# A change to a kernel

A Trainium2 kernel in raw Bass. Each change is traced through the code before it is run; then its result is given, and at the end why.

## The inputs

From the reference program:

~~~python
kernel_name = 'mk_metaformer_d1_conv_nhwc768_r2_e43b19'
~~~

The reference program's inputs, by name, type and shape:

~~~text
x: float32 [4, 32, 32, 384]
L0_conv_in_proj_w: float32 [384, 384]
L0_conv_conv_w: float32 [192, 1, 3, 3]
L0_conv_conv_b: float32 [192]
L0_conv_x_proj_w: float32 [4, 56, 192]
L0_conv_dt_projs_w: float32 [4, 192, 24]
L0_conv_dt_projs_b: float32 [4, 192]
L0_conv_A_logs: float32 [768, 16]
L0_conv_Ds: float32 [768]
L0_conv_out_norm_g: float32 [192]
L0_conv_out_norm_b: float32 [192]
L0_conv_out_proj_w: float32 [384, 192]
L0_ffn_Wg: float32 [8, 384]
L0_ffn_bg: float32 [8]
L0_ffn_W1: float32 [8, 469, 384]
L0_ffn_W2: float32 [8, 469, 384]
L0_ffn_W3: float32 [8, 384, 469]
~~~

## The kernel

This version passes the check below. Parts that the changes do not touch are left out, as marked.

~~~python
from contextlib import ExitStack
import concourse.bass as bass
from concourse import mybir
F32 = mybir.dt.float32
BF16 = mybir.dt.bfloat16
I32 = mybir.dt.int32
U32 = mybir.dt.uint32
ALU = mybir.AluOpType
ACT = mybir.ActivationFunctionType
AX_X = mybir.AxisListType.X
P = 128
NB, HH, WW, DM = 4, 32, 32, 384
L = HH * WW
DI, NS, R, ND = 192, 16, 24, 4
PAIRS = NB // 2
CG = 3
KC = DM // P
TT = L // P
HALF = 512
NE, F = 8, 469
# ... lines 21 to 26 left out
KORDER = (0, 2, 1, 3)
PREP = (2, 3, 0, 1)
ROW = DM + 3
MEAN, RSTD, NUM = DM, DM + 1, DM + 2
MAX_LOG = 80.5
F_LAST = F - (FC - 1) * P
def build(nc, x, w_in, conv_w, conv_b, w_xd, w_dt, bias_row, a_log, d_skip, ln_g, ln_b, w_out,
          w_gate, b_gate, w1, w2, w3, sel, ident_d, half_ones, tri_d, out):
    ctx = ExitStack()
    with ctx:
# ... lines 37 to 40 left out
        def sems(*ns):
            return [sem(n) for n in ns]
# ... lines 43 to 46 left out
        ident = sb("ident", [P, P])
# ... lines 48 to 51 left out
        one = sb("one", [P, 1])
        small = sb("small", [P, 16, 6])
        mv = sb("mv", [P, 16, 2])
        rstd = sb("rstd", [P, 16])
        gate = sb("gate", [P, TILES, NE])
        wg = sb("wg", [P, KC, NE])
# ... lines 58 to 60 left out
        ARENA = 51700
        arena = sb("arena", [P, ARENA])
# ... lines 63 to 68 left out
        GL = CG * L
        g3 = lambda ap: ap.rearrange("p (j l) -> p j l", j=CG)
        X = [carve(GL) for _ in range(U)]
        dA = [carve(GL) for _ in range(2)]
        delta, du = [None] * 2, [None] * 2
# ... lines 74 to 76 left out
        post_at = top[0]
# ... lines 78 to 86 left out
        wout = carve(CG * DM).rearrange("p (j m) -> p j m", j=CG)
# ... lines 88 to 90 left out
        dsk = carve(ND * CG).rearrange("p (k j) -> p k j", k=ND)
# ... lines 92 to 94 left out
        X3, dA3, delta3, du3 = ([g3(t) for t in ts_] for ts_ in (X, dA, delta, du))
        xc3, y3 = g3(xc), g3(y)
        xin = [X[b].rearrange("p (t c) -> p t c", t=TT) for b in range(2)]
        xnT = [dA[b].rearrange("p (k l) -> p k l", k=KC) for b in range(2)]
        padf = arena[:, 2 * GL:2 * GL + CG * PW * PW]
        pad = padf.rearrange("p (j h w) -> p j h w", j=CG, h=PW)
        acc3 = delta3[0]
        win = du[0][:, 0:KC * DM].rearrange("p (k m) -> p k m", k=KC)
        zs = arena[:, 10 * GL:11 * GL]
        zs3 = g3(zs)
# ... lines 105 to 110 stand in the diff
                 for i in range(2)]
        wxd = y[:, 0:CG * ND * P].rearrange("p (k j m) -> p k j m", k=ND, j=CG)
# ... lines 113 to 119 stand in the diff
        z2 = xc
        tn = [arena[:, xc_at + i * DM:xc_at + (i + 1) * DM] for i in range(4)]
        tnT = [arena[:, xc_at + (4 + i) * DM:xc_at + (5 + i) * DM].rearrange("p (k m) -> p k m", k=KC)
               for i in range(2)]
        top[0] = 0
        W1 = carve(KC * NE * F).rearrange("p (k n) -> p k n", k=KC)
        W2 = carve(KC * NE * F).rearrange("p (k n) -> p k n", k=KC)
        W3 = carve(FC * NE * DM).rearrange("p (k n) -> p k n", k=FC)
        assert top[0] <= post_at
        top[0] = trow0_at
        trow0f = carve(2 * TT * ROW)
        trow0 = trow0f.rearrange("p (t c) -> p t c", t=2 * TT)
        top[0] = max(top[0], late_at)
        iota_n = carve(NT)
        rev = carve(NE)
        hot = carve(TILES * NE).rearrange("p (t e) -> p t e", t=TILES)
# ... lines 136 to 140 left out
        base = carve(NE)
# ... lines 142 to 146 left out
        xn = [carve(DM) for _ in range(2)]
        xsT = [carve(KC * P).rearrange("p (k m) -> p k m", k=KC) for _ in range(2)]
        act1 = [carve(F) for _ in range(2)]
        hid = [carve(F) for _ in range(2)]
        hidT = [carve(FC * P).rearrange("p (k m) -> p k m", k=FC) for _ in range(2)]
        yo = [carve(DM) for _ in range(2)]
        pad_row = sb("pad_row", [P, ROW])
        gap = sb("gap", [P, 4])
        psum = ctx.enter_context(nc.psum_tensor("psum", [P, 8, HALF], F32))
        bank = [psum[:, i, :] for i in range(8)]
        Y3 = psum[:, 0:6, :].rearrange("p (j h) n -> p j (h n)", j=CG)
        V3 = [psum[:, 2 + 2 * j:4 + 2 * j, :].rearrange("p h n -> p (h n)") for j in range(CG)]
        s_const, s_consts2, s_padrow, s_setup, s_vset, s_alog = sems(
            "const_loaded", "late_const_loaded", "pad_row_ready", "setup_done", "dve_setup", "a_log_clamped")
        s_x = sems("x_loaded_0", "x_loaded_1")
# ... lines 162 to 170 stand in the diff
        s_bcps, s_bc, s_dA, s_dbu, s_scan, s_hc, s_xfree = sems(
            "bc_in_psum", "bc_ready", "dA_ready", "dbu_ready", "scan_done", "hc_ready", "x_slot_free")
        s_yrow, s_skip, s_ysum, s_mean, s_yc, s_sq, s_var2, s_std2, s_yn, s_yg, s_zld, s_yz = sems(
            "y_row_taken", "skip_added", "y_summed", "mean_in_psum", "yc_ready", "sq_ready", "var_in_psum",
            "std2_ready", "yn_ready", "yg_ready", "z_loaded", "yz_ready")
        s_xr = sems("x_again_0", "x_again_1")
        s_ops, s_t, s_tv, s_ts, s_cols, s_num, s_tn, s_tTps, s_tT, s_gps, s_gate, s_tst = sems(
            "out_in_psum", "t_ready", "t_var_ready", "t_std_ready", "row_columns", "row_numbers", "tn_ready",
            "tnT_in_psum", "tnT_ready", "gate_in_psum", "gate_ready", "t_stored")
        s_vch, s_ach, s_gch = sems("dve_chain", "act_chain", "pool_chain")
        s_wl, s_t0, s_hot, s_cum, s_slot, s_scat, s_zf = sems(
# ... lines 182 to 184 left out
        s_yst = sems("y_tile_stored_0", "y_tile_stored_1")
        s_gap, s_xnn, s_eTps, s_eT, s_h, s_sil, s_hid, s_hTps, s_hT, s_yps, s_yo = sems(
            "gap_written", "tile_normed", "xsT_in_psum", "xsT_ready", "hidden_in_psum", "silu_ready", "hidden_ready",
# ... lines 188 to 193 stand in the diff
        @block.sync
        def _(sp):
            def load_x(p):
# ... lines 197 to 200 left out
            sp.dma_start(ident[:, :], ident_d).then_inc(s_const, 16)
            sp.dma_start(xin[1], x[1].rearrange("(t q) c -> q t c", q=P)).then_inc(s_x[1], 16)
            sp.dma_start(win, w_in).then_inc(s_win, 16)
            for dst, src in ((mean_w[:, :], half_ones), (tri[:, :], tri_d), (selw[0:96], sel), (A, a_log),
                             (cw, conv_w), (cb, conv_b), (brow, bias_row), (dsk, d_skip), (lng, ln_g),
                             (lnb, ln_b), (wout, w_out), (wg[:, :, :], w_gate),
                             (bg[:, :], b_gate.partition_broadcast(P))):
                sp.dma_start(dst, src).then_inc(s_const, 16)
            for p in range(PAIRS):
                if p:
                    sp.wait_ge(s_ops, 16 * p)
                sp.dma_start(wxd, w_xd).then_inc(s_wprep, 16)
                sp.dma_start(wdt[0:64], w_dt).then_inc(s_wprep, 16)
                sp.wait_ge(s_z, 6 * (p + 1))
                if p:
                    sp.wait_ge(s_zld, 16 * p)
                    sp.wait_ge(s_tst, 16)
                sp.dma_start(z_dram, zs).then_inc(s_zst, 16)
                def store_steps(i):
                    sp.wait_ge(s_du, ND * p + i + 1)
                    sp.dma_start(step_dram[i, 0], delta[i]).then_inc(s_stepst[i], 16)
                    sp.dma_start(step_dram[i, 1], du[i]).then_inc(s_stepst[i], 16)
                for i, kk in enumerate(PREP):
                    sp.wait_ge(s_split, ND * p + i + 1)
                    for r, part in enumerate(parts[i % 2]):
# ... lines 226 to 229 left out
                for i in range(2):
                    sp.wait_ge(s_scan, (ND * p + i + 1) * SN + C_SCAN)
                    sp.wait_ge(s_stepst[i], 32 * (p + 1))
                    sp.dma_start(delta[i], step_dram[i, 0]).then_inc(s_steps[i], 16)
# ... lines 234 to 253 stand in the diff
            sp.dma_start(trow0f, t_dram).then_inc(s_t0, 16)
            for k in range(KC):
                sp.dma_start(W2[:, k, :], w2[k]).then_inc(s_wl, 16)
# ... lines 257 to 259 left out
            def load_rows(n, slot_):
                sp.dma_start(xs[slot_], sorted_in[bass.ds(n * P, P), :]).then_inc(s_xs[slot_], 16)
# ... lines 262 to 268 left out
        def _(g):
            g.memset(pad_row[:, 0:NUM], 0.0).then_inc(s_gch, 1)
            g.iota(pad_row[:, NUM:NUM + 1].bitcast(I32), [[0, 1]], base=TOK, channel_multiplier=0).then_inc(s_gch, 1)
# ... lines 272 to 278 left out
                g.dma_start(sorted_in[n * P:(n + 1) * P, :], pad_row[:, :]).then_inc(s_zf, 16)
            for p in range(PAIRS):
                if p:
# ... lines 282 to 287 stand in the diff
                    c = ND * p + kk
                    with g.Fori(0, NS // U) as i:
                        for u in range(U):
                            n = i * U + u
                            g.wait_ge(s_bc, n * 4 + (c * 4 * NS + 4 + C_BC))
                            for j in range(CG):
# ... lines 294 to 302 stand in the diff
                    g.tensor_tensor(y3[:, j, :], y3[:, j, :], g3(z2)[:, j, :], ALU.mult).then_inc(s_yz, 1)
            g.iota(iota_n, [[1, NT]], base=0, channel_multiplier=0, allow_small_or_imprecise_dtypes=True)\
             .then_inc(s_gch, 1)
            g.iota(rev, [[-1, NE]], base=NE, channel_multiplier=0, allow_small_or_imprecise_dtypes=True)\
# ... lines 307 to 313 stand in the diff
            g.wait_ge(s_t0, 16)
            for t in range(2 * TT):
                g.indirect_dma_start(sorted_in, bass.IndirectOffsetOnAxis(slot_u[:, t:t + 1], 0),
                                     trow0[:, t, :], None).then_inc(s_scat, 16)
            def store_rows(n, slot_):
                g.wait_ge(s_gap, n + 1)
                g.wait_ge(s_yo, n + 1)
                g.tensor_tensor(gap[:, slot_:slot_ + 1], one[:, :], one[:, :], ALU.mult).then_inc(s_gap, 1)
                g.indirect_dma_start(out, bass.IndirectOffsetOnAxis(xs[slot_][:, NUM:NUM + 1].bitcast(U32), 0),
# ... lines 323 to 330 left out
        def _(a):
            count = [0]
            def own(ins):
                count[0] += 1
                ins.then_inc(s_ach, 1)
                a.wait_ge(s_ach, count[0])
            a.sem_inc(s_bc, C_BC)
            for p in range(PAIRS):
                a.wait_ge(s_var, p + 1)
                a.activation(rstd[:, :], rstd[:, :], ACT.Sqrt).then_inc(s_std, 1)
# ... lines 341 to 347 left out
                for q in range(6):
                    a.wait_ge(s_proj, p * 12 + 6 + q + 1)
                    j, h = q // 2, q % 2
                    a.activation(zs3[:, j, h * HALF:(h + 1) * HALF], bank[2 + q], ACT.Silu).then_inc(s_z, 1)
                if p:
                    a.wait_ge(s_gps, 16 * p)
                for j in range(CG):
                    a.wait_ge(s_conv, p * CG + j + 1)
                    a.activation(xcT3[:, j, :].rearrange("p (w h) -> p w h", w=WW),
                                 acc3[:, j, :].rearrange("p (h w) -> p w h", w=WW), ACT.Silu).then_inc(s_xc, 1)
                for j in range(CG):
                    a.activation(xc3[:, j, :], acc3[:, j, :], ACT.Silu).then_inc(s_xc, 1)
                a.preload_act_table_set("natural_log_exp_and_others")
                if p == 0:
                    a.wait_ge(s_alog, 1)
# ... lines 363 to 371 stand in the diff
                        a.wait_ge(s_stack[par], 96 * (2 * p + 1))
                    for h in range(2):
                        cs = slice(h * HALF, (h + 1) * HALF)
# ... lines 375 to 393 stand in the diff
                    a.wait_ge(s_hc, n * CG + (c * SN + CG - U * CG + C_HC))
                    for h in range(2):
                        for q, dst in enumerate((Bs[u], Cs[u])):
                            a.wait_ge(s_bcps, n * 4 + (c * 4 * NS + 2 * h + q + 1))
                            a.activation(dst[:, h * HALF:(h + 1) * HALF], bank[6 + q], ACT.Copy).then_inc(s_bc, 1)
                def exps(kk, n, u):
                    c = ND * p + kk
                    for j in range(CG):
                        a.wait_ge(s_scan, n * CG + (c * SN + j + 1 - 2 * CG + C_SCAN))
                        a.activation(dA3[u % 2][:, j, :], delta3[steps_of(kk)][:, j, :], ACT.Exp,
                                     scale=A[:, KORDER[kk], j, n:n + 1] if isinstance(n, int)
                                     else A[:, KORDER[kk], j, bass.ds(n, 1)]).then_inc(s_dA, 1)
                a.wait_ge(s_zst, 16 * (p + 1))
                a.wait_ge(s_du, ND * (p + 1))
                a.wait_ge(s_stack[0], 192 * (p + 1))
                a.wait_ge(s_stack[1], 192 * (p + 1))
                copies(0, 0, 0)
                for kk in range(ND):
                    if kk >= 2:
# ... lines 413 to 419 stand in the diff
                        copies(kk, u + 1, (u + 1) % U)
                    with a.Fori(1, NS // U - 1) as i:
                        for u in range(U):
                            exps(kk, i * U + u, u)
                            copies(kk, i * U + u + 1, (u + 1) % U)
                    for u in range(U):
                        n = NS - U + u
                        exps(kk, n, u)
                        if n + 1 < NS:
                            copies(kk, n + 1, (u + 1) % U)
                        elif kk + 1 < ND:
                            copies(kk + 1, 0, 0)
                for h in range(2):
                    cs = slice(h * HALF, (h + 1) * HALF)
                    a.wait_ge(s_yc, 2 * p + h + 1)
                    a.activation(sq3[:, :, cs], y3[:, :, cs], ACT.Square).then_inc(s_sq, 1)
                for h in range(2):
                    a.wait_ge(s_var2, 2 * p + h + 1)
                    a.activation(std[:, h * HALF:(h + 1) * HALF], bank[2 + h], ACT.Sqrt, bias=eps5[:, :])\
                     .then_inc(s_std2, 1)
                for j in range(CG):
# ... lines 441 to 462 stand in the diff
            a.preload_act_table(ACT.Silu)
            with a.Fori(0, NT // 2 - 1) as i:
                for u in range(2):
# ... lines 466 to 471 left out
        def _(v):
            count = [0]
            def own(ins):
                count[0] += 1
                ins.then_inc(s_vch, 1)
                v.wait_ge(s_vch, count[0])
            v.memset(eps5[:, :], 1e-5)
            v.memset(one[:, :], 1.0).then_inc(s_vset, 1)
            v.sem_inc(s_dbu, C_DBU)
            v.sem_inc(s_scan, C_SCAN)
            v.sem_inc(s_xfree, C_X)
            for p in range(PAIRS):
# ... lines 484 to 491 left out
                v.tensor_scalar(rstd[:, :], mv[:, :, 1], 1e-6, None, ALU.add).then_inc(s_var, 1)
                v.wait_ge(s_std, p + 1)
                own(v.reciprocal(rstd[:, :], rstd[:, :]))
                for b in range(2):
                    for t in range(TT):
                        q = b * TT + t
                        v.tensor_scalar(xin[b][:, t, :], xin[b][:, t, :], mv[:, q, 0:1], rstd[:, q:q + 1],
                                        ALU.subtract, ALU.mult).then_inc(s_xn, 1)
# ... lines 500 to 505 left out
                for q in range(6):
                    j, h = q // 2, q % 2
                    v.wait_ge(s_proj, p * 12 + q + 1)
                    v.tensor_copy(pad[:, j, 1 + 16 * h:17 + 16 * h, 1:1 + WW],
                                  bank[2 + q].rearrange("p (h w) -> p h w", w=WW)).then_inc(s_xh, 1)
                v.wait_ge(s_xh, p * 6 + 6)
                for t in range(9):
                    dy, dx = t // 3, t % 3
                    for j in range(CG):
                        src = pad[:, j, dy:dy + HH, dx:dx + WW]
                        dst = acc3[:, j, :].rearrange("p (h w) -> p h w", w=WW)
                        if t == 0:
                            ins = v.tensor_scalar(dst, src, cw[:, j, 0:1], cb[:, j:j + 1], ALU.mult, ALU.add)
                        else:
                            ins = v.scalar_tensor_tensor(dst, src, cw[:, j, t:t + 1], dst, ALU.mult, ALU.add)
                        if t == 8:
                            ins.then_inc(s_conv, 1)
# ... lines 523 to 531 stand in the diff
                    if i >= 2:
                        v.wait_ge(s_stack[par], 96 * (2 * p + 1))
                    own(v.tensor_tensor(res[lo], xd[par][lo], hi, ALU.subtract))
# ... lines 535 to 549 stand in the diff
                    c = ND * p + kk
                    if kk < 2:
                        v.wait_ge(s_du, ND * (p + 1))
                    else:
                        v.wait_ge(s_steps[kk - 2], 32 * (p + 1))
                    step = -1 if KORDER[kk] >= 2 else 1
                    with v.Fori(0, NS // U) as i:
                        for u in range(U):
                            n = i * U + u
                            v.wait_ge(s_bc, n * 4 + (c * 4 * NS + 3 + C_BC))
                            v.wait_ge(s_xfree, n + (c * NS + 1 - U + C_X))
                            v.tensor_tensor(X3[u], du3[steps_of(kk)], Bs[u][:, None, :].to_broadcast([P, CG, L]),
                                            ALU.mult).then_inc(s_dbu, 1)
                            v.wait_ge(s_dbu, n + (c * NS + 1 + C_DBU))
# ... lines 564 to 569 left out
                for j in range(CG):
                    ins = v.scalar_tensor_tensor(y3[:, j, :], xc3[:, j, :], dsk[:, 0, j:j + 1], y3[:, j, :],
# ... lines 572 to 574 left out
                v.wait_ge(s_xfree, ND * NS * (p + 1) + C_X)
                for j in range(CG):
                    v.tensor_tensor(y3[:, j, :].rearrange("p (h w) -> p h w", w=WW),
                                    Y3[:, j, :].rearrange("p (w h) -> p h w", w=WW),
                                    y3[:, j, :].rearrange("p (h w) -> p h w", w=WW), ALU.add).then_inc(s_ysum, 1)
                for h in range(2):
                    cs = slice(h * HALF, (h + 1) * HALF)
                    v.wait_ge(s_mean, 2 * p + 2)
                    v.tensor_tensor(y3[:, :, cs], y3[:, :, cs],
                                    bank[h][:, None, :].to_broadcast([P, CG, HALF]), ALU.subtract)\
                     .then_inc(s_yc, 1)
                v.wait_ge(s_std2, 2 * p + 2)
                own(v.reciprocal(std, std))
# ... lines 588 to 618 stand in the diff
                                bg[:, None, :].to_broadcast([P, 2 * TT, NE]), ALU.add).then_inc(s_gate, 1)
            v.wait_ge(s_gate, PAIRS)
            v.wait_ge(s_gch, 4)
            E3 = [P, TILES, NE]
            bc = lambda ap: ap[:, None, :].to_broadcast(E3)
            own(v.tensor_reduce(best, gate[:, :, :], AX_X, ALU.max))
            own(v.tensor_tensor(hot, gate[:, :, :], best[:, :, None].to_broadcast(E3), ALU.is_equal))
            own(v.tensor_tensor(hot, hot, bc(rev), ALU.mult))
            own(v.tensor_reduce(best, hot, AX_X, ALU.max))
            v.tensor_tensor(hot, bc(rev), best[:, :, None].to_broadcast(E3), ALU.is_equal).then_inc(s_hot, 1)
            v.wait_ge(s_cum, 2)
            inside = bank[3][:, 0:TILES * NE].rearrange("p (t e) -> p t e", e=NE)
            totals = bank[4][:, 0:TILES * NE].rearrange("p (t e) -> p t e", e=NE)
            for e in range(NE):
                ins = v.tensor_tensor_scan(pre[:, :, e], ones[:, 0:TILES], totals[:, :, e], 0.0, ALU.mult, ALU.add)
# ... lines 634 to 644 left out
            own(v.tensor_tensor(pre, pre, hot, ALU.mult))
            own(v.tensor_reduce(slot, pre, AX_X, ALU.add))
            v.tensor_copy(slot_u[:, :], slot).then_inc(s_slot, 1)
            own(v.tensor_tensor(cmp, iota_n[:, :, None].to_broadcast([P, NT, NE]),
                                ends[:, None, :].to_broadcast([P, NT, NE]), ALU.is_ge))
            own(v.tensor_reduce(ef, cmp, AX_X, ALU.add))
            own(v.tensor_scalar(ef, ef, float(NE - 1), None, ALU.min))
            v.tensor_copy(expert_i[:, :], ef).then_inc(s_slot, 1)
            v.wait_ge(s_scat, 16 * TILES)
            def norm(n, k, f):
                v.wait_ge(s_xs[k], f * 16 + 16)
                if not (isinstance(n, int) and n < 2):
                    v.wait_ge(s_eTps, n - 1)
                v.tensor_scalar(xn[k % 2], xs[k][:, 0:DM], xs[k][:, MEAN:MEAN + 1], xs[k][:, RSTD:RSTD + 1],
                                ALU.subtract, ALU.mult).then_inc(s_xnn, 1)
# ... lines 660 to 665 stand in the diff
                v.wait_ge(s_hTps, n + 1)
                v.tensor_copy(hidT[u][:, 0:FC - 1, :],
                              bank[5][:, 0:(FC - 1) * P].rearrange("p (k m) -> p k m", k=FC - 1)).then_inc(s_hT, 1)
                v.tensor_copy(hidT[u][0:F_LAST, FC - 1, :], bank[5][0:F_LAST, (FC - 1) * P:FC * P])\
                 .then_inc(s_hT, 1)
            def y_out(n, k, stored):
                u = k % 2
                v.wait_ge(s_yps, n + 1)
                if stored is not None:
                    v.wait_ge(s_yst[u], stored * 16)
                v.tensor_tensor(yo[u], bank[6 + u][:, 0:DM], xs[k][:, 0:DM], ALU.add).then_inc(s_yo, 1)
# ... lines 677 to 697 left out
        def _(pe):
# ... lines 699 to 701 left out
            for p in range(PAIRS):
                if p:
                    pe.wait_ge(s_tT, 16 * p)
                for b in range(2):
                    for k in range(KC):
                        for h in range(2):
                            q = (b * KC + k) * 2 + h
                            pe.wait_ge(s_xn, p * 16 + b * TT + 4 * h + 4)
                            if q >= 2:
                                pe.wait_ge(s_xT, p * 12 + q - 1)
                            for t in range(4):
                                ins = pe.transpose(bank[q % 2][:, t * P:(t + 1) * P],
                                                   xin[b][:, h * 4 + t, k * P:(k + 1) * P], ident[:, :])
# ... lines 715 to 719 left out
                for g in range(12):
# ... lines 721 to 723 left out
                    for b in range(2):
                        for k in range(KC):
                            ins = pe.matmul(bank[2 + g % 6][64 * b:64 * b + 64, :],
                                            win[:, k, j * 64:(j + 1) * 64],
# ... lines 728 to 753 stand in the diff
                    c = ND * p + kk
                    for h in range(2):
                        for q, st in enumerate((stackB[kk], stackC[kk])):
                            pe.wait_ge(s_bc, n * 4 + (c * 4 * NS + 2 * h + q - 1 + C_BC))
                            lhs = selw[0:96, n, :] if isinstance(n, int) else \
                                selw[0:96, bass.ds(n, 1), :].rearrange("k o m -> k (o m)")
                            pe.matmul(bank[6 + q], lhs, st[0:96, h * HALF:(h + 1) * HALF],
                                      start=True, stop=True).then_inc(s_bcps, 1)
                def sums(kk, n, u, last=False):
                    c = ND * p + kk
                    for j in range(CG):
                        pe.wait_ge(s_hc, n * CG + (c * SN + j + 1 + C_HC))
                        for h in range(2):
                            ins = pe.matmul(Y3[:, j, h * HALF:(h + 1) * HALF], ident[:, :],
                                            X3[u][:, j, h * HALF:(h + 1) * HALF], start=False, stop=last,
                                            skip_group_check=True)
                    ins.then_inc(s_xfree, 1)
# ... lines 771 to 776 left out
                pe.wait_ge(s_vread, CG * ND * (p + 1))
                pe.wait_ge(s_hi, 2 * ND * (p + 1))
# ... lines 779 to 781 left out
                spread(0, 0)
                spread(0, 1)
                for kk in range(ND):
# ... lines 785 to 787 left out
                    with pe.Fori(0, NS // U - 1) as i:
                        for u in range(U):
                            spread(kk, i * U + u + 2)
                            sums(kk, i * U + u, u)
                    for u in range(U):
# ... lines 793 to 803 stand in the diff
                        ins = pe.matmul(bank[h], mean_w[:, :], y3[:, j, h * HALF:(h + 1) * HALF],
                                        start=(j == 0), stop=(j == CG - 1))
                    ins.then_inc(s_mean, 1)
                for h in range(2):
                    pe.wait_ge(s_sq, 2 * p + h + 1)
                    for j in range(CG):
# ... lines 810 to 840 stand in the diff
            pe.matmul(bank[4][:, 0:TILES * NE], ones[:, :], hotf, start=True, stop=True).then_inc(s_cum, 1)
            pe.wait_ge(s_slot, 2)
            pe.wait_ge(s_scat, 16 * TILES)
            pe.wait_ge(s_wl, 16 * (2 * KC + FC))
            expert_reg = [pe.alloc_register("expert_even"), pe.alloc_register("expert_odd")]
            def fetch_expert(n, u):
                at = expert_i[0:1, n:n + 1] if isinstance(n, int) else expert_i[0:1, bass.ds(n, 1)]
                pe.reg_load(expert_reg[u], at)
            def expert(u):
                return pe.snap(expert_reg[u], min_val=0, max_val=NE - 1)
            def rows_T(n, u):
                pe.wait_ge(s_xnn, n + 1)
                if not (isinstance(n, int) and n == 0):
                    pe.wait_ge(s_eT, n)
# ... lines 855 to 868 stand in the diff
                if not (isinstance(n, int) and n == 0):
                    pe.wait_ge(s_hT, n * 2)
                for k in range(FC):
                    m = P if k < FC - 1 else F_LAST
                    ins = pe.transpose(bank[5][0:m, k * P:(k + 1) * P], hid[u][:, k * P:k * P + m], ident[:, :])
                ins.then_inc(s_hTps, 1)
            def down(n, u, e):
                pe.wait_ge(s_hT, n * 2 + 2)
                if not (isinstance(n, int) and n < 2):
                    pe.wait_ge(s_yo, n - 1)
                for k in range(FC):
                    m = P if k < FC - 1 else F_LAST
                    ins = pe.matmul(bank[6 + u][:, 0:DM], hidT[u][0:m, k, :], W3[0:m, k, bass.ds(e * DM, DM)],
                                    start=(k == 0), stop=(k == FC - 1))
# ... lines 883 to 899 stand in the diff
            with pe.Fori(0, (NT - 4) // 2) as i:
                tile_step(i * 2 + 3, 1)
                tile_step(i * 2 + 4, 0)
            tile_step(NT - 1, 1, more=False)
            hidden_T(NT - 1, 1)
            down(NT - 1, 1, expert(1))
def kernel(**inputs):
# ... lines 907 to 920 left out
    for k in range(ND):
        for j in range(CG):
            for b in range(2):
                rows = slice(64 * b, 64 * b + 64)
# ... lines 925 to 969 left out
~~~

## The check

Each version is built for the chip and then run in the instruction-level simulator with its race detector on. The run must end, and the outputs must be finite and agree with the reference within bounds. A version can fail by a data race, a semaphore race, a deadlock, NaN or inf, wrong values, a read of memory that it has not written, or a refusal by the build. The simulator fills memory that was never written with NaN and refuses most reads of bytes that still belong to an earlier tile.

## Change 1, to the kernel above

~~~diff
--- before.py
+++ after.py
@@ -105,6 +105,7 @@
         xcT, xcT3 = X[0], X3[0]
         E = [X[1], X[2]]
         one_e = X[3]
+        ln_e = arena[:, post_at:post_at + GL]
         xd = [dA[0][:, 0:L], dA[0][:, L:2 * L]]
         res = dA[0][:, 2 * L:3 * L]
         parts = [[dA[1][:, (3 * i + r) * (L // 2):(3 * i + r + 1) * (L // 2)].bitcast(BF16) for r in range(3)]
@@ -113,7 +114,8 @@
         wdt = y[:, CG * ND * P:2 * CG * ND * P].rearrange("p (k j m) -> p k j m", k=ND, j=CG)
         top[0] = post_at
         trow = carve(2 * TT * ROW).rearrange("p (t c) -> p t c", t=2 * TT)
-        sq = trow.rearrange("p t c -> p (t c)")[:, TT * ROW:TT * ROW + GL]
+        row_of = trow.rearrange("p (t b) c -> p t b c", b=2)
+        sq = du[1]
         sq3 = g3(sq)
         std = carve(L)
         trow0_at = top[0]
@@ -162,9 +164,9 @@
         s_var, s_std, s_xn, s_xTps, s_xT, s_win, s_proj, s_xh, s_z, s_zst, s_pad, s_conv, s_xc = sems(
             "var_ready", "std_ready", "xn_ready", "xT_in_psum", "xT_ready", "win_loaded", "proj_in_psum",
             "xh_ready", "z_ready", "z_stored", "pad_cleared", "conv_done", "xc_ready")
-        s_wprep, s_xdps, s_xd, s_hi, s_split, s_vps, s_e, s_ln, s_u, s_vread, s_delta, s_du = sems(
-            "prep_weights", "xd_in_psum", "xd_ready", "hi_ready", "split_ready", "dt_in_psum", "exp_ready",
-            "ln_ready", "one_plus_e_ready", "dt_read", "delta_ready", "du_ready")
+        s_wprep, s_xdps, s_xd, s_hi, s_split, s_vps, s_abs, s_e, s_ln, s_u, s_vread, s_relu, s_delta, s_du = sems(
+            "prep_weights", "xd_in_psum", "xd_ready", "hi_ready", "split_ready", "dt_in_psum", "abs_ready",
+            "exp_ready", "ln_ready", "one_plus_e_ready", "dt_read", "relu_ready", "delta_ready", "du_ready")
         s_stack = sems("stack_loaded_0", "stack_loaded_1")
         s_stepst = sems("step_stored_0", "step_stored_1")
         s_steps = sems("step_loaded_0", "step_loaded_1")
@@ -188,6 +190,7 @@
             "hiddenT_in_psum", "hiddenT_ready", "y_tile_in_psum", "y_tile_ready")
         C_BC, C_DBU, C_SCAN, C_HC, C_X = 2, U, 2 * CG, U * CG, U
         N_CONST = 17
+        GROUPS = 2 * TT // 4
         SN = CG * NS
         steps_of = lambda kk: kk % 2
         block = ctx.enter_context(nc.Block())
@@ -234,20 +237,20 @@
                     sp.dma_start(du[i], step_dram[i, 1]).then_inc(s_steps[i], 16)
                 sp.wait_ge(s_xfree, ND * NS * (p + 1) + C_X)
                 def x_again(b):
-                    sp.dma_start(trow[:, b * TT:(b + 1) * TT, 0:DM],
+                    sp.dma_start(row_of[:, :, b, 0:DM],
                                  x[2 * p + b].rearrange("(t q) c -> q t c", q=P)).then_inc(s_xr[b], 16)
                 x_again(0)
+                x_again(1)
                 sp.wait_ge(s_skip, p + 1)
                 sp.wait_ge(s_zst, 16 * (p + 1))
                 sp.dma_start(z2, z_dram).then_inc(s_zld, 16)
                 if p + 1 < PAIRS:
                     load_x(p + 1)
-                sp.wait_ge(s_var2, 2 * (p + 1))
-                x_again(1)
                 if p + 1 < PAIRS:
-                    sp.wait_ge(s_cols, p + 1)
+                    sp.wait_ge(s_cols, GROUPS * (p + 1))
                     sp.wait_ge(s_num, p + 1)
                     sp.dma_start(t_dram, trow.rearrange("q t c -> q (t c)")).then_inc(s_tst, 16)
+            sp.wait_ge(s_var2, 2 * PAIRS)
             for k in range(KC):
                 sp.dma_start(W1[:, k, :], w1[k]).then_inc(s_wl, 16)
             sp.wait_ge(s_gps, 16 * PAIRS)
@@ -282,6 +285,9 @@
                     g.memset(padf, 0.0).then_inc(s_pad, 1)
                 for i, kk in enumerate(PREP):
                     c = ND * p + i
+                    g.wait_ge(s_relu, c + 1)
+                    g.wait_ge(s_ln, c + 1)
+                    g.tensor_tensor(delta[i % 2], delta[i % 2], ln_e, ALU.add).then_inc(s_delta, 1)
                     g.wait_ge(s_delta, c + 1)
                     g.tensor_tensor(du[i % 2], delta[i % 2], xc if kk < 2 else xcT, ALU.mult).then_inc(s_du, 1)
                 for kk in range(ND):
@@ -294,9 +300,9 @@
                                 g.wait_ge(s_scan, n * CG + (c * SN + j + 1 + C_SCAN))
                                 g.tensor_tensor(X3[u][:, j, :], X3[u][:, j, :], Cs[u], ALU.mult)\
                                  .then_inc(s_hc, 1)
-                g.wait_ge(s_var2, 2 * (p + 1))
-                g.iota(trow[:, :, NUM].bitcast(I32), [[P, 2 * TT]], base=p * 2 * L, channel_multiplier=1)\
-                 .then_inc(s_num, 1)
+                g.wait_ge(s_xfree, ND * NS * (p + 1) + C_X)
+                g.iota(row_of[:, :, :, NUM].bitcast(I32), [[P, TT], [L, 2]], base=p * 2 * L,
+                       channel_multiplier=1).then_inc(s_num, 1)
                 g.wait_ge(s_zld, 16 * (p + 1))
                 for j in range(CG):
                     g.wait_ge(s_yg, CG * p + j + 1)
@@ -307,7 +313,7 @@
              .then_inc(s_gch, 1)
             g.wait_ge(s_zf, 16 * NT)
             g.wait_ge(s_slot, 1)
-            g.wait_ge(s_cols, PAIRS)
+            g.wait_ge(s_cols, GROUPS * PAIRS)
             for t in range(2 * TT, TILES):
                 g.indirect_dma_start(sorted_in, bass.IndirectOffsetOnAxis(slot_u[:, t:t + 1], 0),
                                      trow[:, t - 2 * TT, :], None).then_inc(s_scat, 16)
@@ -363,9 +369,8 @@
                     own(a.activation(A, A, ACT.Exp))
                     own(a.mul(A, A, -1.0))
                 a.wait_ge(s_xc, 6 * (p + 1))
-                for i, kk in enumerate(PREP):
-                    c = ND * p + i
-                    par = i % 2
+                def xd_out(i):
+                    c, par = ND * p + i, i % 2
                     if i >= 2:
                         a.wait_ge(s_vps, 3 * (c - 1))
                         a.wait_ge(s_split, c - 1)
@@ -375,19 +380,26 @@
                         a.wait_ge(s_xdps, 2 * c + h + 1)
                         a.activation(xd[par][:, cs], bank[h], ACT.Identity, bias=brow).then_inc(s_xd, 1)
                         a.activation(parts[par][0][64:128, cs], bank[h][64:128, :], ACT.Copy).then_inc(s_hi, 1)
+                xd_out(0)
+                if p:
+                    a.wait_ge(s_tst, 16)
+                for i in range(ND):
+                    c, par = ND * p + i, i % 2
                     if i >= 2:
-                        a.wait_ge(s_delta, c - 1)
-                        a.wait_ge(s_stepst[par], 32 * (p + 1))
+                        a.wait_ge(s_relu, c - 1)
                     for j in range(CG):
                         a.wait_ge(s_vps, 3 * c + j + 1)
-                        ins = a.activation(g3(E[par])[:, j, :], V3[j], ACT.Abs)
-                    own(ins)
+                        a.activation(g3(E[par])[:, j, :], V3[j], ACT.Abs).then_inc(s_abs, 1)
+                    if i + 1 < ND:
+                        xd_out(i + 1)
+                    a.wait_ge(s_abs, CG * (c + 1))
                     a.activation(E[par], E[par], ACT.Exp, scale=-1.0).then_inc(s_e, 1)
                     a.wait_ge(s_e, c + 1)
                     if i:
+                        a.wait_ge(s_relu, c)
                         a.wait_ge(s_delta, c)
                     a.activation(one_e, E[par], ACT.Identity, bias=one[:, :]).then_inc(s_u, 1)
-                    a.activation(delta[par], E[par], ACT.Ln, bias=one[:, :]).then_inc(s_ln, 1)
+                    a.activation(ln_e, E[par], ACT.Ln, bias=one[:, :]).then_inc(s_ln, 1)
                 def copies(kk, n, u):
                     c = ND * p + kk
                     a.wait_ge(s_dbu, n + (c * NS + 1 - U + C_DBU))
@@ -413,7 +425,7 @@
                         a.wait_ge(s_steps[kk - 2], 32 * (p + 1))
                     for u in range(U):
                         exps(kk, u, u)
-                        if kk == 2 and u == 0:
+                        if kk == 2 and u == 1:
                             a.wait_ge(s_xfree, (ND * p + 2) * NS + C_X)
                             for j in range(CG):
                                 a.activation(y3[:, j, :], Y3[:, j, :], ACT.Copy).then_inc(s_yrow, 1)
@@ -441,22 +453,25 @@
                     a.wait_ge(s_yn, CG * p + j + 1)
                     a.activation(y3[:, j, :], y3[:, j, :], ACT.Identity, bias=lnb[:, j:j + 1],
                                  scale=lng[:, j:j + 1]).then_inc(s_yg, 1)
-                a.wait_ge(s_tv, p + 1)
-                a.activation(rstd[:, :], rstd[:, :], ACT.Sqrt).then_inc(s_ts, 1)
-                for q in range(2 * TT):
-                    n = 16 * p + q
-                    a.wait_ge(s_tTps, n + 1)
-                    if q >= 2:
-                        a.wait_ge(s_gps, n - 1)
-                    a.activation(tnT[q % 2], bank[q % 2][:, 0:KC * P].rearrange("p (k m) -> p k m", k=KC),
-                                 ACT.Copy).then_inc(s_tT, 1)
+                for g in range(GROUPS + 1):
+                    if g < GROUPS:
+                        a.wait_ge(s_tv, GROUPS * p + g + 1)
+                        a.activation(rstd[:, 4 * g:4 * g + 4], rstd[:, 4 * g:4 * g + 4], ACT.Sqrt).then_inc(s_ts, 1)
+                    if g:
+                        for q in range(4 * g - 4, 4 * g):
+                            n = 16 * p + q
+                            a.wait_ge(s_tTps, n + 1)
+                            if q >= 2:
+                                a.wait_ge(s_gps, n - 1)
+                            a.activation(tnT[q % 2], bank[q % 2][:, 0:KC * P].rearrange("p (k m) -> p k m", k=KC),
+                                         ACT.Copy).then_inc(s_tT, 1)
             a.wait_ge(s_scat, 16 * TILES)
             def xsT_out(n, u):
                 a.wait_ge(s_eTps, n + 1)
                 a.activation(xsT[u], bank[0][:, 0:KC * P].rearrange("p (k m) -> p k m", k=KC), ACT.Copy)\
                  .then_inc(s_eT, 1)
             def silu(n, u):
-                a.wait_ge(s_h, n + 1)
+                a.wait_ge(s_h, n * 2 + 1)
                 a.activation(act1[u], bank[1 + u][:, 0:F], ACT.Silu).then_inc(s_sil, 1)
             xsT_out(0, 0)
             xsT_out(1, 1)
@@ -523,9 +538,8 @@
                     if t < 8:
                         own(ins)
                 lo = slice(64, 128)
-                for i, kk in enumerate(PREP):
-                    c = ND * p + i
-                    par = i % 2
+                def split(i):
+                    c, par = ND * p + i, i % 2
                     hi, mid, low = (t[lo] for t in parts[par])
                     v.wait_ge(s_xd, 2 * c + 2)
                     v.wait_ge(s_hi, 2 * c + 2)
@@ -535,15 +549,21 @@
                     own(v.tensor_copy(mid, res[lo]))
                     own(v.tensor_tensor(res[lo], res[lo], mid, ALU.subtract))
                     v.tensor_copy(low, res[lo]).then_inc(s_split, 1)
+                split(0)
+                v.wait_ge(s_xc, 6 * (p + 1))
+                for i in range(ND):
+                    c, par = ND * p + i, i % 2
+                    if i >= 2:
+                        v.wait_ge(s_stepst[par], 32 * (p + 1))
+                    for j in range(CG):
+                        v.wait_ge(s_abs, CG * c + j + 1)
+                        v.tensor_scalar(delta3[par][:, j, :], V3[j], 0.0, None, ALU.max).then_inc(s_vread, 1)
+                    if i + 1 < ND:
+                        split(i + 1)
                     v.wait_ge(s_u, c + 1)
                     own(v.scalar_tensor_tensor(one_e, one_e, -1.0, E[par], ALU.add, ALU.subtract))
-                    v.wait_ge(s_ln, c + 1)
-                    for j in range(CG):
-                        ins = v.scalar_tensor_tensor(delta3[par][:, j, :], V3[j], 0.0, delta3[par][:, j, :],
-                                                     ALU.max, ALU.add)
-                        ins.then_inc(s_vread, 1)
                     v.wait_ge(s_vread, CG * (c + 1))
-                    v.tensor_tensor(delta[par], delta[par], one_e, ALU.subtract).then_inc(s_delta, 1)
+                    v.tensor_tensor(delta[par], delta[par], one_e, ALU.subtract).then_inc(s_relu, 1)
                 v.wait_ge(s_stack[0], 192 * (p + 1))
                 v.wait_ge(s_stack[1], 192 * (p + 1))
                 for kk in range(ND):
@@ -588,31 +608,36 @@
                 v.wait_ge(s_sq, 2 * p + 2)
                 for j in range(CG):
                     v.tensor_tensor(y3[:, j, :], y3[:, j, :], std, ALU.mult).then_inc(s_yn, 1)
-                for q in range(2 * TT + 1):
-                    if q < 2 * TT:
-                        if q % TT == 0:
-                            v.wait_ge(s_xr[q // TT], 16 * (p + 1))
-                        v.wait_ge(s_ops, 16 * p + q + 1)
-                        v.tensor_tensor(trow[:, q, 0:DM], bank[4 + q % 4][:, 0:DM], trow[:, q, 0:DM], ALU.add)\
-                         .then_inc(s_t, 1)
-                    if q:
-                        v.wait_ge(s_t, 16 * p + q)
-                        ins = v.bn_stats(small[:, q - 1, :], trow[:, q - 1, 0:DM])
-                own(ins)
-                for t in range(2 * TT):
-                    ins = v.bn_aggr(mv[:, t, :], small[:, t, :])
-                own(ins)
-                v.tensor_scalar(rstd[:, :], mv[:, :, 1], 1e-5, None, ALU.add).then_inc(s_tv, 1)
-                v.wait_ge(s_ts, p + 1)
-                own(v.reciprocal(rstd[:, :], rstd[:, :]))
-                v.tensor_copy(trow[:, :, MEAN], mv[:, :, 0])
-                v.tensor_copy(trow[:, :, RSTD], rstd[:, :]).then_inc(s_cols, 1)
+                for b in range(2):
+                    v.wait_ge(s_xr[b], 16 * (p + 1))
                 v.wait_ge(s_yz, CG * (p + 1))
-                for q in range(2 * TT):
-                    if q >= 4:
-                        v.wait_ge(s_tTps, 16 * p + q - 3)
-                    v.tensor_scalar(tn[q % 4], trow[:, q, 0:DM], mv[:, q, 0:1], rstd[:, q:q + 1],
-                                    ALU.subtract, ALU.mult).then_inc(s_tn, 1)
+                for g in range(GROUPS + 1):
+                    rows = range(4 * g, 4 * g + 4)
+                    if g < GROUPS:
+                        for q in rows:
+                            v.wait_ge(s_ops, 16 * p + q + 1)
+                            v.tensor_tensor(trow[:, q, 0:DM], bank[4 + q % 4][:, 0:DM], trow[:, q, 0:DM], ALU.add)\
+                             .then_inc(s_t, 1)
+                        for q in rows:
+                            v.wait_ge(s_t, 16 * p + q + 1)
+                            ins = v.bn_stats(small[:, q, :], trow[:, q, 0:DM])
+                        own(ins)
+                        for q in rows:
+                            ins = v.bn_aggr(mv[:, q, :], small[:, q, :])
+                        own(ins)
+                        v.tensor_scalar(rstd[:, 4 * g:4 * g + 4], mv[:, 4 * g:4 * g + 4, 1], 1e-5, None, ALU.add)\
+                         .then_inc(s_tv, 1)
+                    if g:
+                        before = slice(4 * g - 4, 4 * g)
+                        v.wait_ge(s_ts, GROUPS * p + g)
+                        own(v.reciprocal(rstd[:, before], rstd[:, before]))
+                        v.tensor_copy(trow[:, before, MEAN], mv[:, before, 0])
+                        v.tensor_copy(trow[:, before, RSTD], rstd[:, before]).then_inc(s_cols, 1)
+                        for q in range(4 * g - 4, 4 * g):
+                            if q >= 4:
+                                v.wait_ge(s_tTps, 16 * p + q - 3)
+                            v.tensor_scalar(tn[q % 4], trow[:, q, 0:DM], mv[:, q, 0:1], rstd[:, q:q + 1],
+                                            ALU.subtract, ALU.mult).then_inc(s_tn, 1)
                 v.wait_ge(s_gps, 16 * (p + 1))
                 v.tensor_tensor(gate[:, p * 2 * TT:(p + 1) * 2 * TT, :],
                                 bank[2][:, 0:2 * TT * NE].rearrange("p (t e) -> p t e", e=NE),
@@ -660,6 +685,7 @@
             def gated(n, k):
                 u = k % 2
                 v.wait_ge(s_sil, n + 1)
+                v.wait_ge(s_h, n * 2 + 2)
                 v.tensor_tensor(hid[u], act1[u], bank[3 + u][:, 0:F], ALU.mult).then_inc(s_hid, 1)
             def hidT_out(n, k):
                 u = k % 2
@@ -728,26 +754,29 @@
                                             xnT[b][:, k, h * HALF:(h + 1) * HALF], start=(k == 0), stop=(k == KC - 1))
                     ins.then_inc(s_proj, 1)
                 pe.wait_ge(s_wprep, 32 * (p + 1))
-                for i, kk in enumerate(PREP):
-                    k = KORDER[kk]
-                    c = ND * p + i
+                def xd_rows(i):
+                    kk, c = PREP[i], ND * p + i
                     src = xc3 if kk < 2 else xcT3
                     pe.wait_ge(s_xc, 6 * p + (6 if kk < 2 else 3))
                     if i:
                         pe.wait_ge(s_hi, 2 * c)
                     for h in range(2):
                         for j in range(CG):
-                            ins = pe.matmul(bank[h], wxd[:, k, j, :], src[:, j, h * HALF:(h + 1) * HALF],
+                            ins = pe.matmul(bank[h], wxd[:, KORDER[kk], j, :], src[:, j, h * HALF:(h + 1) * HALF],
                                             start=(j == 0), stop=(j == CG - 1))
                         ins.then_inc(s_xdps, 1)
-                    if i == 0:
-                        pe.wait_ge(s_z, 6 * (p + 1))
+                xd_rows(0)
+                pe.wait_ge(s_z, 6 * (p + 1))
+                for i in range(ND):
+                    c = ND * p + i
+                    if i + 1 < ND:
+                        xd_rows(i + 1)
                     pe.wait_ge(s_xd, 2 * c + 2)
                     for j in range(CG):
                         if i:
                             pe.wait_ge(s_vread, CG * (c - 1) + j + 1)
                         for h in range(2):
-                            ins = pe.matmul(bank[2 + 2 * j + h], wdt[0:64, k, j, :],
+                            ins = pe.matmul(bank[2 + 2 * j + h], wdt[0:64, KORDER[PREP[i]], j, :],
                                             xd[i % 2][0:64, h * HALF:(h + 1) * HALF], start=True, stop=True)
                         ins.then_inc(s_vps, 1)
                 def spread(kk, n):
@@ -793,11 +822,9 @@
                         n = NS - U + u
                         if n + 2 < NS:
                             spread(kk, n + 2)
-                        elif n + 2 == NS and kk + 1 < ND:
-                            spread(kk + 1, 0)
+                        elif kk + 1 < ND:
+                            spread(kk + 1, n + 2 - NS)
                         sums(kk, n, u, last=(kk % 2 == 1 and u == U - 1))
-                    if kk + 1 < ND:
-                        spread(kk + 1, 1)
                 pe.wait_ge(s_ysum, CG * (p + 1))
                 for h in range(2):
                     for j in range(CG):
@@ -810,31 +837,42 @@
                         ins = pe.matmul(bank[2 + h], mean_w[:, :], sq3[:, j, h * HALF:(h + 1) * HALF],
                                         start=(j == 0), stop=(j == CG - 1))
                     ins.then_inc(s_var2, 1)
+                def project(q):
+                    for w in range(2):
+                        if q >= 4:
+                            pe.wait_ge(s_t, p * 16 + q + w - 3)
+                    for j in range(CG):
+                        for b in range(2):
+                            ins = pe.matmul(bank[4 + (q + b) % 4][:, 0:DM],
+                                            y3[64 * b:64 * b + 64, j, q // 2 * P:(q // 2 + 1) * P],
+                                            wout[64 * b:64 * b + 64, j, :], start=(j == 0), stop=(j == CG - 1))
+                            if j == CG - 1:
+                                ins.then_inc(s_ops, 1)
+                def rows_to_channels(q):
+                    pe.wait_ge(s_tn, 16 * p + q + 1)
+                    if q >= 2:
+                        pe.wait_ge(s_tT, 16 * p + q - 1)
+                    for k in range(KC):
+                        ins = pe.transpose(bank[q % 2][:, k * P:(k + 1) * P], tn[q % 4][:, k * P:(k + 1) * P],
+                                           ident[:, :])
+                    ins.then_inc(s_tTps, 1)
+                def gates(q):
+                    pe.wait_ge(s_tT, 16 * p + q + 1)
+                    for k in range(KC):
+                        ins = pe.matmul(bank[2][:, q * NE:(q + 1) * NE], tnT[q % 2][:, k, :], wg[:, k, :],
+                                        start=(k == 0), stop=(k == KC - 1))
+                    ins.then_inc(s_gps, 1)
                 pe.wait_ge(s_yz, CG * (p + 1))
-                for q in range(2 * TT):
-                    b, t = q // TT, q % TT
-                    if q >= 4:
-                        pe.wait_ge(s_t, p * 16 + q - 3)
-                    for j in range(CG):
-                        ins = pe.matmul(bank[4 + q % 4][:, 0:DM], y3[64 * b:64 * b + 64, j, t * P:(t + 1) * P],
-                                        wout[64 * b:64 * b + 64, j, :], start=(j == 0), stop=(j == CG - 1))
-                    ins.then_inc(s_ops, 1)
-                for q in range(2 * TT + 1):
-                    if q < 2 * TT:
-                        pe.wait_ge(s_tn, 16 * p + q + 1)
-                        if q >= 2:
-                            pe.wait_ge(s_tT, 16 * p + q - 1)
-                        for k in range(KC):
-                            ins = pe.transpose(bank[q % 2][:, k * P:(k + 1) * P], tn[q % 4][:, k * P:(k + 1) * P],
-                                               ident[:, :])
-                        ins.then_inc(s_tTps, 1)
-                    if q >= 1:
-                        n = q - 1
-                        pe.wait_ge(s_tT, 16 * p + n + 1)
-                        for k in range(KC):
-                            ins = pe.matmul(bank[2][:, n * NE:(n + 1) * NE], tnT[n % 2][:, k, :], wg[:, k, :],
-                                            start=(k == 0), stop=(k == KC - 1))
-                        ins.then_inc(s_gps, 1)
+                for g in range(GROUPS + 1):
+                    if g < GROUPS:
+                        project(4 * g)
+                        project(4 * g + 2)
+                    if g:
+                        for q in range(4 * g - 4, 4 * g):
+                            rows_to_channels(q)
+                            if q:
+                                gates(q - 1)
+                gates(2 * TT - 1)
             pe.wait_ge(s_hot, 1)
             hotf = hot.rearrange("p t e -> p (t e)")
             pe.matmul(bank[3][:, 0:TILES * NE], tri[:, :], hotf, start=True, stop=True).then_inc(s_cum, 1)
@@ -855,14 +893,14 @@
                 for k in range(KC):
                     ins = pe.transpose(bank[0][:, k * P:(k + 1) * P], xn[u][:, k * P:(k + 1) * P], ident[:, :])
                 ins.then_inc(s_eTps, 1)
-            def hidden(n, u, e):
-                pe.wait_ge(s_eT, n + 1)
-                if not (isinstance(n, int) and n < 2):
-                    pe.wait_ge(s_hid, n - 1)
-                for w, bk in ((W1, bank[1 + u]), (W2, bank[3 + u])):
-                    for k in range(KC):
-                        ins = pe.matmul(bk[:, 0:F], xsT[u][:, k, :], w[:, k, bass.ds(e * F, F)],
-                                        start=(k == 0), stop=(k == KC - 1))
+            def hidden(w, bk, n, u, e):
+                if w is W1:
+                    pe.wait_ge(s_eT, n + 1)
+                    if not (isinstance(n, int) and n < 2):
+                        pe.wait_ge(s_hid, n - 1)
+                for k in range(KC):
+                    ins = pe.matmul(bk[:, 0:F], xsT[u][:, k, :], w[:, k, bass.ds(e * F, F)],
+                                    start=(k == 0), stop=(k == KC - 1))
                 ins.then_inc(s_h, 1)
             def hidden_T(n, u):
                 pe.wait_ge(s_hid, n + 1)
@@ -883,17 +921,18 @@
                 ins.then_inc(s_yps, 1)
             def tile_step(n, u, more=True):
                 e, e_before = expert(u), expert(1 - u)
-                hidden(n, u, e)
+                hidden(W1, bank[1 + u], n, u, e)
+                hidden_T(n - 1, 1 - u)
+                hidden(W2, bank[3 + u], n, u, e)
                 if more:
                     fetch_expert(n + 1, 1 - u)
-                hidden_T(n - 1, 1 - u)
-                if more:
                     rows_T(n + 1, 1 - u)
                 down(n - 1, 1 - u, e_before)
             fetch_expert(0, 0)
             rows_T(0, 0)
             rows_T(1, 1)
-            hidden(0, 0, expert(0))
+            hidden(W1, bank[1], 0, 0, expert(0))
+            hidden(W2, bank[3], 0, 0, expert(0))
             fetch_expert(1, 1)
             tile_step(1, 1)
             tile_step(2, 0)
~~~

### Trace

1. Hunks in order.
- `ln_e` is a new GL view at `post_at`. `row_of` views `trow` as (t b). `sq` moves from `trow` to `du[1]`.
- New semaphores `s_abs` and `s_relu`; new `GROUPS` = 4.
- SP: both `x_again` calls go early and interleaved. `s_cols` thresholds are scaled. The `s_var2` wait moves before W1.
- Pool: takes the `delta += ln_e` add. The iota is reshaped and waits `s_xfree`.
- ACT: `xd_out` is pipelined, Ln goes to `ln_e`, the `Y3` copy moves to u == 1, and the tail is in groups of four.
- DVE: `split` is pipelined, the relu is written early, and the tail is grouped.
- PE: `xd_rows` is pipelined, spreads come earlier, `project` handles pairs of rows, and the transposes and gates are grouped.
- Experts: `hidden` is split in two, with `s_h` counting two per tile.

2. Space of `ln_e`. GL = 3*1024 = 3072. `trow` holds 16*387 = 6192 columns from `post_at`, so `ln_e` lies inside it. Does it touch `zs`, at 10*3072 = 30720 to 33792? W1+W2+W3 take 11256+11256+12288 = 34800 and `assert top[0] <= post_at` holds, so `post_at` is at least 34800. They are disjoint. In pair 1 the old `trow` is still being stored, but ACT has `a.wait_ge(s_tst, 16)` before any Ln. `Bs`/`Cs` are written only after `a.wait_ge(s_du, ND * (p + 1))`, when Pool has read the last `ln_e`. The carves after `post_at` (lines 78 to 86) are left out, so the place of the stacks, which are loaded during the preparation, cannot be fixed.

3. `ln_e` reuse. ACT at i = 1, p = 0 waits `s_delta` ≥ 1, posted by Pool's add that read `ln_e`. Pool waits `s_relu` ≥ c+1 and `s_ln` ≥ c+1, then its own `s_delta` before the multiply. `one_e` is rewritten after `s_relu` ≥ c, posted after DVE's last read of it. E[par] at i = 2 waits `s_relu` ≥ 1, so stage 0's correction has read it. All close.

4. Relu output. `delta3[0]` is also `acc3`; can DVE overwrite it while ACT reads it for `xc`? `v.wait_ge(s_xc, 6 * (p + 1))` stands before the loop. At i = 2 DVE waits `s_stepst[0]` ≥ 32(p+1); that store itself waited `s_du`, so Pool's reads of delta[0] are complete, and du[0] is free as well. The result is relu - corr + ln, the same sum as before.

5. PSUM in preparation. DVE reads V3[j] only after `s_abs` ≥ 3c+j+1, so ACT has left those two banks. PE at i = 1 rewrites V3[j] after `s_vread` ≥ j+1, which implies the Abs. Banks 0/1: `xd_rows(1)` waits `s_hi` ≥ 2, posted by ACT's second reader of each bank. No collision.

6. Cycle in preparation? PE: xd_rows(0), xd_rows(1), V(0), xd_rows(2) (`s_hi` ≥ 4, from xd_out(1)). ACT: xd_out(0), Abs(0), xd_out(1), Ln(0), Abs(1), xd_out(2). xd_out(2) needs `s_vps` ≥ 3, `s_split` ≥ 1 and the stack load for i = 0, all earlier. DVE: split(0), relu(0), split(1), correction(0), relu(1), split(2). At i = 2 it waits for the step store; split(2), which SP may be awaiting, is already done. At i = 3 split(3) is done. The placement of `store_steps` (226 to 229) is left out, but du(0) and du(1) require no more than the stack stores of i = 0 and i = 0,1. No cycle is visible.

7. `Y3` copy and spreads. PE at kk = 1, n = 14 issues spread(2,0); at n = 15 spread(2,1), then sums(1,15). spread(2,1) needs copies(2,0), which ACT issues after exps(1,15). copies(2,0) needs hc of n = 12, not sums(1,15). ACT then does exps(2,0), copies(2,1), exps(2,1), the last needing scan(1,15), and only then waits `s_xfree` for sums(1,15). No edge returns from that copy to sums(1,15).

8. `sq` in `du[1]`. ACT squares after `s_yc`, which follows DVE's final `du3` reads. PE finishes before `s_var2`. Next writers are Pool in the next pair and, after `s_gps` 32, the weight loads beyond W1 (W1 ends at 11256, below du[1]). This frees the second half of `trow`, so `x_again(1)` needs only the `s_xfree` wait that precedes it; `std` is carved after `trow`.

9. Row order. q = 2t+b: `x_again(b)` fills row_of[:, :, b]. `project(q)` writes row q+b from batch b, position q//2. The iota gives 128t + 1024b + 2048p + partition, the same token. `gate`, `slot_u`, `trow` and `trow0` share index q. Consistent.

10. `project` opens two groups at once in banks 4+q%4 and the next one. The Trainium skill (PSUM page) says a first matmul clears one bank only and that different row tiles are not able to access the same bank at the same time; here the banks differ. project(4) waits `s_t` ≥ 1 and 2, project(6) ≥ 3 and 4, for the banks they overwrite. The last pair, q = 14, waits 12 from DVE, which is group 2's total.

11. Tail interleave. DVE g = 0 adds 4 rows and posts `s_tv` 1. PE g = 1 projects rows 4 to 7 before waiting `s_tn`. DVE g = 1 adds them, posts `s_tv` 2, waits `s_ts` 1, writes tn 0..3. ACT g = 1 takes `s_tv` 2, then rows 0..3, where row 3 needs gates(1). PE: rows 3 needs tT 2, gates(2) needs tT 3, then project(8). DVE g = 2 waits `s_ops` 12: reachable. At g = 4 nothing is projected; rows 12..15 drain and gates(15) follows the loop. `s_gps` reaches 16, `s_cols` 4, `s_ts` 4 per pair. tn overlays `z2`, guarded by `v.wait_ge(s_yz, CG * (p + 1))` before the loop.

12. Same-engine reads in the tail: bn_stats waits `s_t`, and the aggregate follows `own(ins)`. The reciprocal is owned before tn reads it. The rstd columns of group g and of the group before are disjoint, so ACT's Sqrt does not meet DVE's reciprocal.

13. `s_cols` 4 with `s_num` gates the `t_dram` store; iota writes only NUM. In pair 1 `x_again` follows SP's own `s_tst` wait.

14. Experts. Tile n posts `s_h` 2n+1 after W1 and 2n+2 after W2. silu reads bank 1+u at 2n+1, gated reads bank 3+u at 2n+2. hidden_T(n-1) now sits before W2(n) and needs gated(n-1), whose `s_h` 2n is already posted. It also needs hidT_out(n-2), so a DVE order with gated(n) ahead of hidT_out(n-1) cannot block it. xsT[u] is rewritten after rows_T of a later tile, issued behind both W2 matmuls; the tensor page states that matmuls complete in program order. `e_before` is snapped before the fetch.

15. Weighing. Every new wait count is reachable and every printed reuse is ordered. The riskiest access is ACT's Ln into `ln_e` over `trow` and the space after `post_at`. It closes on `a.wait_ge(s_tst, 16)` and `a.wait_ge(s_du, ND * (p + 1))` for `trow` and `Bs`/`Cs`. The unseen place of the stacks is the remaining doubt, and would give a race or wrong values. The forecast is a pass.

Verdict before the run: it passes the check (chance of passing: 80 in 100).

### Result

The version failed with a data race.

~~~text
RaceCondition: Single-core race (core 0)
WRITE(arena) without proper synchronization with prior op READ(arena) which is DVE instruction #93, but this WRITE is only synchronized with DVE instructions through #92.
Prior Instruction I-4748 : DVE TensorCopy wait:S[dve_chain]>=17 out=[dt.bfloat16@arena_set+6650368:[[103400, 64], [1, 1024]]] in=[dt.float32@arena_set+3323136:[[51700, 64], [1, 1024]]]  update:S[split_ready]++1
Current Instruction I-4758 : DVE TensorTensor wait:S[hi_ready]>=4 out=[dt.float32@arena_set+3323136:[[51700, 64], [1, 1024]]] in=[dt.float32@arena_set+3322112:[[51700, 64], [1, 1024]], dt.bfloat16@arena_set+6651392:[[103400, 64], [1, 1024]]] op=AluOpType.subtract  update:S[dve_chain]++1
~~~

## Trying a fix

The READ line is the last copy of `split(0)`: it reads `res[lo]` (column 14336 of `arena`) into `low` and posts `s_split`. The WRITE line is the first subtract of `split(1)`: `hi_ready` at 4 is 2c+2 with c = 1, and its output is the same 1024 columns. The last `own` in `split(0)` covers DVE only through #92, not copy #93. Before the change, `own` on the `one_e` correction and the `s_vread` wait stood between two splits. The change puts only `s_xc`, `s_abs` and the relus there; none waits for #93. Splits 2 and 3 still follow an owned correction issued after the preceding split. The repair must wait for that copy: `s_split` at c is exactly its count. Inside `split` it serves every adjacent split in both pairs.

~~~diff
--- before.py
+++ after.py
@@ -542,4 +542,6 @@
                     c, par = ND * p + i, i % 2
                     hi, mid, low = (t[lo] for t in parts[par])
+                    if i:
+                        v.wait_ge(s_split, c)
                     v.wait_ge(s_xd, 2 * c + 2)
                     v.wait_ge(s_hi, 2 * c + 2)
~~~

Each split posts `s_split` once, so before `split(i)` the count c is reached by the copy already issued, in pair 1 from 5 upwards. DVE waits on its own earlier work, which adds no cycle and no space. The fault should close. What may remain is a second race the first one hid, chiefly `ln_e` over the stacks, whose carves are left out; the printed tail and expert waits appear to close. Chance of passing: 77 in 100.

The patched version passed the check.

The run confirms that waiting for the preceding split's copy clears the reported race, and no further fault appeared, though the patched version was not run on a chip. The patch cures the fault and keeps the pipelining. For splits 2 and 3 the wait asks for nothing new, since the owned correction before them already covers the preceding copy. Pair 1's `split(0)` skips the wait, and the owned correction issued after pair 0's `split(3)` orders it.

## Why change 1 failed

The message supplies the rule: a DVE write needs a semaphore path from the completion of the earlier DVE read, or an explicit drain behind that read, even though both are on one engine. Before the change, the owned `one_e` correction and the `s_vread` wait after each split supplied that path, since both wait on DVE instructions issued after the copy. The wait on `s_split` adds the real ordering rather than hiding the pair.

On a chip harm is unlikely, not run. The Trainium skill's PSUM page calls the VectorE queue strict FIFO, and its VectorE page reports that one intervening DVE op removes the stale same-engine reads it measured. Here the hazard is write-after-read, with three DVE instructions in between, so that harm is unlikely is an inference.

The trace in hindsight. No step visited `res`. Step 5 treated the PSUM banks and step 6 treated `split` only as a node in a possible cycle. Step 12 checked same-engine order in the tail alone. Step 15 then claimed "every printed reuse is ordered", which is false.

Listing the DVE sequence would have shown it: split(0), three relus, the first subtract of split(1), and only behind that subtract the first wait that covers the copy. The patched version puts a wait for the copy at the head of every split but the first of a pair.

To carry over. When a software-pipelined loop moves a stage ahead of the same engine's completion waits, list each scratch buffer shared between trips. Check that the last unowned read of one trip is still waited for, directly or through a later instruction of that engine, before the next trip's first write to that buffer.
